# A change to a kernel

A Trainium2 kernel in Tile for eight cores. Each change is traced through the code before it is run; then its result is given, and at the end why.

## The inputs

From the reference program:

~~~python
kernel_name = 'mk_prb_d1_jaxref_r8_58298f'
_drawn_inputs = setup_float32
def setup_float32(seed: int=0):
    np.random.seed(seed)
    _w = jnp.asarray
    def _L0_attn_setup():
        import jax, jax.numpy as jnp
        import numpy as np
        N_HEAD = 16
        key = jax.random.key(0)
        k1, k2, k3, k4, k5 = jax.random.split(key, 5)
        B, T, C = (8, 256, 128)
        hs = C // N_HEAD
        return {'ids': jax.random.normal(k1, (B, T, C), dtype=jnp.float32), 'qkv_w': jax.random.normal(k2, (3 * hs, C), dtype=jnp.float32) * C ** (-0.5), 'qkv_b': jax.random.normal(k3, (3 * hs,), dtype=jnp.float32) * 0.02, 'proj_w': jax.random.normal(k4, (C, C), dtype=jnp.float32) * C ** (-0.5), 'proj_b': jax.random.normal(k5, (C,), dtype=jnp.float32) * 0.02}
    _L0_attn_in = _L0_attn_setup()
    def _L0_ffn_setup():
        import jax, jax.numpy as jnp
        import numpy as np
        B, T, D, FF, E, TOP_K = (4, 256, 128, 512, 8, 2)
        key = jax.random.key(0)
        k0, k1, k2, k3 = jax.random.split(key, 4)
        x = jax.random.normal(k0, (B, T, D), dtype=jnp.float32)
        router_w = jax.random.normal(k1, (E, D), dtype=jnp.float32) * D ** (-0.5)
        w1 = jax.random.normal(k2, (E, D, FF), dtype=jnp.float32) * D ** (-0.5)
        w2 = jax.random.normal(k3, (E, FF, D), dtype=jnp.float32) * FF ** (-0.5)
        return {'x': x, 'router_w': router_w, 'w1': w1, 'w2': w2}
    _L0_ffn_in = _L0_ffn_setup()
    _d = {'L0_attn_ids': _L0_attn_in['ids'], 'L0_attn_qkv_w': _L0_attn_in['qkv_w'], 'L0_attn_qkv_b': _L0_attn_in['qkv_b'], 'L0_attn_proj_w': _L0_attn_in['proj_w'], 'L0_attn_proj_b': _L0_attn_in['proj_b'], 'L0_ffn_router_w': _L0_ffn_in['router_w'], 'L0_ffn_w1': _L0_ffn_in['w1'], 'L0_ffn_w2': _L0_ffn_in['w2']}
    _x0 = _d['L0_attn_ids']
    _d['L0_attn_ids'] = jax.random.normal(jax.random.fold_in(jax.random.key(0), 1), (16, 256, 128), dtype=_x0.dtype)
    del _x0
    return _d
def setup_float32(seed=0):
    import zlib
    import numpy as np
    out = dict(_drawn_inputs(seed))
    spreads = {}
    factors = {'L0_attn_proj_b': 198.065,
     'L0_ffn_router_w': 8.0,
     'L0_ffn_w1': 7.826,
     'L0_ffn_w2': 7.146,
     'L0_attn_qkv_b': 2.726}
    for name, (base, spread) in spreads.items():
        noise = np.random.default_rng([zlib.crc32(name.encode()), seed]).standard_normal(out[name].shape)
        drawn = base * np.exp(spread * noise) if base else spread * noise
        out[name] = jnp.asarray(drawn.astype(out[name].dtype))
    for name, factor in factors.items():
        out[name] = (out[name] * factor).astype(out[name].dtype)
    return out
def setup_inputs():
    return {k: jnp.asarray(v).astype(jnp.bfloat16) for k, v in setup_float32(0).items()}
~~~

## The kernel

This version passes the check below.

~~~python
import numpy as np
import ml_dtypes
import concourse.bass as bass
from concourse import mybir
BF = mybir.dt.bfloat16
F32 = mybir.dt.float32
ALU = mybir.AluOpType
ACTF = mybir.ActivationFunctionType
AX = mybir.AxisListType
ET = mybir.EngineType
def input_shard_spec():
    return {"L0_attn_ids": (None, ("core_a", "core_b", "hbm"), None)}
def _consts():
    P = 128
    i = np.arange(P)
    b = np.arange(16)
    c1 = np.zeros((P, 288))
    c1[:, 0:128] = np.eye(P)
    c2 = c1[:, 128:]
    c2[:, 0:16] = (i % 16)[:, None] < b[None, :]
    c2[:, 16:32] = (i % 16)[:, None] == b[None, :]
    c2[:, 32:48] = (i // 8)[:, None] == b[None, :]
    c2[:, 48:52] = (i // 32)[:, None] == np.arange(4)[None, :]
    c2[:, 64:128] = np.broadcast_to((1024.0 * np.arange(8))[:, None], (8, 8)).reshape(64)
    def blk(n):
        return i[:, None] // n == i[None, :] // n
    cb = np.concatenate([
        blk(32) & (i[:, None] <= i[None, :]),
        blk(8) & (i[:, None] < i[None, :]),
        i[:, None] >= i[None, :],
        np.broadcast_to(np.arange(1, 65), (P, 64)),
    ], axis=1)
    perm = np.zeros((P, 2, 2, P), np.float32)
    for h in range(2):
        for u in range(2):
            perm[:, h, u, :] = 2 * i[:, None] + u - 128 * h == i[None, :]
    c3 = np.zeros((8, P, 9), np.float32)
    for pid in range(8):
        c3[pid, :, 0] = i // 16 < pid
        c3[pid, :, 1:9] = np.arange(8) < pid
    return (c1.astype(ml_dtypes.bfloat16), cb.astype(ml_dtypes.bfloat16), c3,
            perm.reshape(P, 512).astype(ml_dtypes.bfloat16))
def kernel(tc, ins, outs):
    nc = tc.nc
    x, out = ins["L0_attn_ids"], outs[0]
    qkv_w, qkv_b = ins["L0_attn_qkv_w"], ins["L0_attn_qkv_b"]
    proj_w, proj_b = ins["L0_attn_proj_w"], ins["L0_attn_proj_b"]
    rw, w1, w2 = ins["L0_ffn_router_w"], ins["L0_ffn_w1"], ins["L0_ffn_w2"]
    c1_np, cb_np, c3_np, perm_np = _consts()
    perm_d = nc.inline_tensor(perm_np, name="perm_d")
    cb_d = nc.inline_tensor(cb_np, name="cb_d")
    c1_d = nc.inline_tensor(c1_np, name="c1_d")
    c3_d = nc.inline_tensor(c3_np, name="c3_d")
    with (
        tc.sbuf_pool(name="sb", bufs=1) as sb,
        tc.sbuf_pool(name="hp", bufs=6) as hp,
        tc.psum_pool(name="pu", bufs=2) as pu,
        tc.psum_pool(name="py", bufs=2) as py,
        tc.psum_pool(name="ps", bufs=1) as ps,
        tc.psum_pool(name="pm", bufs=1) as pm,
        tc.manual_schedule(engines={ET.PE, ET.Activation, ET.DVE, ET.SP, ET.Pool}),
    ):
        xs = sb.tile([128, 4, 128], BF, name="xs")
        c12 = sb.tile([128, 288], BF, name="c12")
        ident, c2 = c12[:, 0:128], c12[:, 128:288]
        cb = sb.tile([128, 448], BF, name="cb")
        perm = sb.tile([128, 2, 2, 128], BF, name="perm")
        xsd = sb.tile([128, 2, 128], BF, name="xsd")
        c3 = sb.tile([128, 9], F32, name="c3")
        wsm = sb.tile([8, 4, 128], BF, name="wsm")
        pw = sb.tile([128, 128], BF, name="pw")
        w8a = sb.tile([128, 128], BF, name="w8a")
        nc.gpsimd.memset(w8a[:], 0.0)
        qb = sb.tile([1, 24], BF, name="qb")
        w1s = sb.tile([128, 8, 512], BF, name="w1s")
        w2s = sb.tile([128, 8, 512], BF, name="w2s")
        call = sb.tile([128, 8], BF, name="call")
        sall = sb.tile([128, 8, 8], F32, name="sall")
        every = [sb.tile([64, 16, 128], BF, name=f"every{t}") for t in range(2)]
        every.append(sb.tile([128, 8, 256], BF, name="every2"))
        nc.sync.dma_start(out=xs[:].rearrange("p t c -> p (t c)"),
                          in_=x[:, :, :].rearrange("b (q t) c -> (b q) (t c)", t=4))
        nc.sync.dma_start(out=c12[:], in_=c1_d[:, :])
        pid = nc.scalar.partition_id()
        nc.scalar.dma_start(out=c3[:], in_=c3_d[bass.ds(pid, 1), :, :].rearrange("o p f -> p (o f)"))
        nc.sync.dma_start(out=wsm[:, 3, :], in_=rw[:, :])
        nc.sync.dma_start(out=wsm[:, 0:3, :], in_=qkv_w[:, :].rearrange("(g r) c -> r g c", g=3))
        def load_w1(e):
            nc.sync.dma_start(out=w1s[:, e, :], in_=w1[e, :, :])
        def load_w2(e):
            nc.sync.dma_start(out=w2s[:, e, :], in_=w2[e, :, :].rearrange("(p k) d -> p (k d)", k=4))
        load_w1(0)
        load_w1(1)
        load_w2(0)
        nc.sync.dma_start(out=qb[:], in_=qkv_b[None, :])
        load_w2(1)
        load_w1(2)
        nc.sync.dma_start(out=cb[:], in_=cb_d[:, :])
        nc.sync.dma_start(out=pw[:], in_=proj_w[:, :])
        load_w1(3)
        load_w2(2)
        nc.sync.dma_start(out=w8a[8:9, :], in_=proj_b[None, :])
        load_w2(3)
        load_w1(4)
        load_w2(4)
        nc.sync.dma_start(out=perm[:].rearrange("p h u m -> p (h u m)"), in_=perm_d[:, :])
        load_w1(5)
        load_w2(5)
        xq = x[:, :, :].rearrange("b (q t) c -> (b q) t c", t=4)
        for h in range(2):
            nc.sync.dma_start(out=xsd[:, h, :], in_=xq[64 * h:64 * h + 64, 0:2, :])
        for e in (6, 7):
            load_w1(e)
            load_w2(e)
        bdi, bd8, low, slot = cb[:, 0:128], cb[:, 128:256], cb[:, 256:384], cb[:, 384:448]
        thr = c2[:, 64:128].rearrange("p (c e) -> p c e", c=8)
        eps = sb.tile([128, 1], F32, name="eps")
        nc.vector.memset(eps[:], 1e-5)
        ones = sb.tile([128, 256], BF, name="ones")
        nc.vector.memset(ones[:], 1.0)
        junk = sb.tile([128, 1], F32, name="junk")
        nc.scalar.activation(junk[:], eps[:], ACTF.Sqrt)
        zz = sb.tile([128, 8], F32, name="zz")
        nc.vector.memset(zz[:], 0.0)
        cx = sb.tile([128, 8], BF, name="cx")
        nc.vector.memset(cx[:], 0.0)
        cum = sb.tile([128, 4, 9], F32, name="cum")
        nc.vector.memset(cum[:], 0.0)
        ohT = sb.tile([128, 512], BF, name="ohT")
        vt = sb.tile([128, 4, 128], BF, name="vt")
        kr = sb.tile([128, 512], BF, name="kr")
        w8b = sb.tile([128, 128], BF, name="w8b")
        spre = sb.tile([128, 128], BF, name="spre")
        warm = pu.tile([128, 256], F32, name="warm", tag="up")
        misc = pm.tile([128, 512], F32, name="misc")
        def warm_up(n, w=256):
            for _ in range(n):
                nc.tensor.matmul(warm[:, 0:w], ones[:, 0:128], ones[:, 0:w], start=True, stop=True)
        warm_up(9)
        cc = tc.collective(replica_groups=[list(range(8))],
                           shared_outs=[call[:], sall[:]] + [t_[:] for t_ in every], sems=6)
        with cc as cc:
            st = sb.tile([128, 4, 6], F32, name="st")
            mv = sb.tile([128, 4, 2], F32, name="mv")
            std = sb.tile([128, 2], F32, name="std")
            ve = sb.tile([128, 2], F32, name="ve")
            mhalf = sb.tile([128, 2], F32, name="mhalf")
            nc.gpsimd.memset(mhalf[:], -0.5)
            for z in (vt[:].rearrange("p t c -> p (t c)"), kr[:], w8b[:], spre[:], ohT[:]):
                nc.gpsimd.memset(z, 0.0)
            nc.gpsimd.memset(ohT[0:9, :], 1.0)
            rstd = sb.tile([128, 4], F32, name="rstd")
            xn = sb.tile([128, 4, 128], BF, name="xn")
            xnT = sb.tile([128, 512], BF, name="xnT")
            xn4 = xnT[:].rearrange("c (p t) -> c t p", t=4)
            xnd = xnT[:].rearrange("c (p t) -> c p t", t=4)[:, :, 0:2]
            xT = sb.tile([128, 512], BF, name="xT")
            wTs = sb.tile([128, 4, 8], BF, name="wTs")
            def stats(ts):
                for t in ts:
                    nc.vector.bn_stats(out=st[:, t, :], in_=xs[:, t, :])
            def aggr(ts):
                for t in ts:
                    nc.vector.bn_aggr(out=mv[:, t, :], in_=st[:, t, :])
            def norm(ts):
                for t in ts:
                    nc.vector.tensor_scalar(xn[:, t, :], xs[:, t, :], mv[:, t, 0:1], rstd[:, t:t + 1],
                                            ALU.subtract, ALU.mult)
            def xn_transpose(b):
                xnT_ps = ps.tile([128, 256], BF, name="xnT_ps", tag="ps")
                for t in range(2):
                    nc.tensor.transpose(xnT_ps[:, t * 128:(t + 1) * 128], xn[:, 2 * b + t, :], ident)
                nc.vector.tensor_copy(xn4[:, 2 * b:2 * b + 2, :], xnT_ps[:].rearrange("c (u p) -> c u p", u=2))
            L16 = sb.tile([128, 16], BF, name="L16")
            nc.gpsimd.tensor_scalar(L16[:], c2[:, 16:32], c3[:, 0:1], None, ALU.mult)
            nc.gpsimd.tensor_tensor(L16[:], L16[:], c2[:, 0:16], ALU.add)
            Ls = sb.tile([128, 16, 8], BF, name="Ls")
            nc.gpsimd.tensor_copy(Ls[:], L16[:, :, None].to_broadcast([128, 16, 8]))
            stats((0, 1))
            aggr((0, 1))
            nc.scalar.activation(std[:], mv[:, 0:2, 1], ACTF.Sqrt, bias=eps[:])
            nc.scalar.activation(junk[:], eps[:], ACTF.Gelu)
            stats((2, 3))
            warm_up(3)
            xT_ps = pu.tile([128, 512], BF, name="xT_ps", tag="up")
            for t in range(4):
                nc.tensor.transpose(xT_ps[:, t * 128:(t + 1) * 128], xs[:, t, :], ident)
            warm_up(1)
            wT_ps = py.tile([128, 4, 8], BF, name="wT_ps", tag="y")
            for g in range(4):
                nc.tensor.transpose(wT_ps[:, g, :], wsm[:, g, :], ident[0:8, 0:8])
            warm_up(1, 128)
            nc.vector.reciprocal(rstd[:, 0:2], std[:])
            aggr((2,))
            norm((0, 1))
            nc.vector.tensor_copy(wTs[:], wT_ps[:])
            nc.vector.tensor_copy(xT[:], xT_ps[:])
            xn_transpose(0)
            aggr((3,))
            nc.vector.tensor_scalar(ve[:], mv[:, 2:4, 1], 1e-5, None, ALU.add)
            nc.gpsimd.tensor_tensor(rstd[:, 2:4], ve[:], mhalf[:], ALU.pow)
            wr = sb.tile([128, 2, 128], BF, name="wr")
            nc.gpsimd.tensor_copy(wr[:].rearrange("o g (b d) -> o g b d", b=16),
                                  wTs[:, 0:2, None, :].to_broadcast([128, 2, 16, 8]))
            units = ([((0, e), (1, e)) for e in range(5)] + [((2, e), (2, e + 1)) for e in (0, 2, 4, 6)] +
                     [((0, 5), (0, 6)), ((0, 7), (1, 5)), ((1, 6), (1, 7))])
            last = len(units) - 1
            ups, hs, ys, bank = {}, {}, {}, {}
            slots = sb.tile([128, 64, 16], BF, name="slots")
            nc.gpsimd.tensor_copy(slots[:], slot[:, :, None].to_broadcast([128, 64, 16]))
            xg = [sb.tile([128, 4, 2, 64], BF, name=f"xg{j}") for j in range(2)]
            S = sb.tile([128, 64, 16], BF, name="S")
            wS = [sb.tile([128, 4, 2, 64], BF, name=f"wS{j}") for j in range(2)]
            PT = sb.tile([128, 8, 128], BF, name="PT")
            yb = [sb.tile([128, 2, 128], BF, name=f"yb{j}") for j in range(4)]
            def up(u):
                ups[u] = pu.tile([128, 1024], F32, name="up", tag="up")
                both = units[u][0][1] == units[u][1][1]
                for j, (t, e) in enumerate(units[u][:1] if both else units[u]):
                    w1v = w1s[:, e, :].rearrange("d (p k) -> d k p", k=4)
                    n = 256 if both else 128
                    if both:
                        rhs = xnd
                    elif t < 2:
                        rhs = xnd[:, 64 * t:64 * t + 64, :]
                    else:
                        rhs = xg[e // 4][:, e % 4, :, :].rearrange("d t s -> d (t s)")
                    for k in range(4):
                        o = (j * 4 + k) * n
                        nc.tensor.matmul(ups[u][:, o:o + n], w1v[:, k, :], rhs, start=True, stop=True)
            def gel(u):
                hs[u] = hp.tile([128, 1024], BF, name="h")
                p = ups.pop(u)
                if u == last:
                    nc.scalar.activation(hs[u][:, 0:512], p[:, 0:512], ACTF.Gelu)
                    nc.scalar.activation(hs[u][:, 512:1024], p[:, 512:1024], ACTF.Gelu)
                else:
                    nc.scalar.activation(hs[u][:], p[:], ACTF.Gelu)
            def down(u):
                if u % 2 == 0 or u > 3:
                    bank[0] = py.tile([128, 2, 2, 128], F32, name="y", tag="y")
                ys[u] = bank[0][:, u % 2, :, :]
                y = [ys[u][:, 0, :], ys[u][:, 1, :]]
                if u == last:
                    y2 = ps.tile([128, 128], F32, name="y2", tag="ps")
                    y[1] = y2[:]
                h = hs.pop(u)
                both = units[u][0][1] == units[u][1][1]
                for j, (t, e) in enumerate(units[u]):
                    for k in range(4):
                        o = k * 256 + j * 128 if both else (j * 4 + k) * 128
                        nc.tensor.matmul(y[j], h[:, o:o + 128], w2s[:, e, k * 128:(k + 1) * 128],
                                         start=(k == 0), stop=(k == 3))
                if units[u][0][0] < 2:
                    ys[u] = y
            acc = sb.tile([128, 2, 128], F32, name="acc")
            res = sb.tile([128, 4, 128], BF, name="res")
            W = sb.tile([128, 2, 8], F32, name="W")
            Wd = sb.tile([128, 2, 8], F32, name="Wd")
            at = sb.tile([128, 4, 128], F32, name="at")
            def accum(u):
                if units[u][0][0] == 2:
                    nc.vector.tensor_copy(yb[units[u][0][1] // 2][:], ys.pop(u))
                    return
                for (t, e), y in zip(units[u], ys.pop(u)):
                    w = Wd[:, t, e:e + 1]
                    if e == 0:
                        nc.vector.tensor_scalar(acc[:, t, :], y, w, None, ALU.mult)
                    else:
                        dst = res if e == 7 else acc
                        nc.vector.scalar_tensor_tensor(dst[:, t, :], y, w, acc[:, t, :], ALU.mult, ALU.add)
            def combine(u):
                for j, (_, e) in enumerate(units[u]):
                    for t in range(2):
                        nc.tensor.matmul(cts[t], PT[64 * t:64 * t + 64, e, :], yb[e // 2][64 * t:64 * t + 64, j, :],
                                         start=(e == 0), stop=(e == 7), skip_group_check=True)
            def send(i, t, b0, b1):
                n = 16 if t < 2 else 8
                src = res[:, t, :] if t < 2 else res[:, 2:4, :].rearrange("p u c -> p (u c)")
                dst = every[t][8 * b0:8 * b1, :, :]
                cc.remote_dma_broadcast_einops(dst, src[n * b0:n * b1, :], remote_sem=cc.sems[i],
                                               repeat="R (b i) f -> S (b R) i f", sizes={"i": n})
                cc.wait_inc(cc.sems[i], 16, acquire=[dst])
                ob = 8 * t if t < 2 else 0
                ov = out[ob + b0:ob + b1, :, :].rearrange("b (r q t) c -> (b r) q t c", r=8, t=4)
                ov = ov[:, :, 0:2, :] if t < 2 else ov[:, :, 2:4, :]
                nc.sync.dma_start(out=ov.rearrange("p q t c -> p q (t c)"),
                                  in_=dst.rearrange("p (q t) c -> p q (t c)", q=8))
            lg_ps = misc[:, 0:40].rearrange("p (t e) -> p t e", t=5)
            nc.tensor.matmul(lg_ps[:, 4, :], ones[:, 0:128], wTs[:, 3, :], start=True, stop=True)
            warm_up(1)
            for t in range(4):
                nc.tensor.matmul(lg_ps[:, t, :], xT[:, t * 128:(t + 1) * 128], wTs[:, 3, :],
                                 start=True, stop=True)
            warm_up(1, 128)
            up(0)
            up(1)
            ssum = sb.tile([128, 8], F32, name="ssum")
            nc.vector.tensor_copy(ssum[:], lg_ps[:, 4, :])
            lg = sb.tile([128, 4, 8], F32, name="lg")
            ms = sb.tile([128, 4, 8], F32, name="ms")
            nc.vector.tensor_tensor(ms[:], mv[:, :, 0:1].to_broadcast([128, 4, 8]),
                                    ssum[:, None, :].to_broadcast([128, 4, 8]), ALU.mult)
            nc.vector.tensor_tensor(lg[:], lg_ps[:, 0:4, :], ms[:], ALU.subtract)
            srt = sb.tile([128, 4, 8], F32, name="srt")
            for t in range(4):
                nc.vector.max(out=srt[:, t, :], in_=lg[:, t, :])
            dd = sb.tile([128, 4], F32, name="dd")
            nc.vector.tensor_tensor(dd[:], srt[:, :, 0], srt[:, :, 1], ALU.subtract)
            mask = sb.tile([128, 4, 8], BF, name="mask")
            nc.vector.tensor_tensor(mask[:], lg[:], srt[:, :, 1:2].to_broadcast([128, 4, 8]), ALU.is_ge)
            nc.vector.tensor_tensor(dd[:], dd[:], rstd[:], ALU.mult)
            norm((2, 3))
            filler = py.tile([128, 256], F32, name="filler", tag="y")
            def fill(n):
                for _ in range(n):
                    nc.tensor.matmul(filler[:], ones[:, 0:128], ones[:], start=True, stop=True)
            fill(3)
            cnt_ps = misc[0:16, 40:48]
            for t in range(4):
                nc.tensor.matmul(cnt_ps, c2[:, 32:48], mask[:, t, :],
                                 start=(t == 0), stop=(t == 3))
            cnt = sb.tile([16, 8], BF, name="cnt")
            nc.vector.tensor_copy(cnt[:], cnt_ps)
            cc.remote_dma_broadcast_einops(call[:], cnt[:], remote_sem=cc.sems[0], repeat="R b e -> S (R b) e")
            cc.wait_inc(cc.sems[0], 16, acquire=[call[:]])
            th = sb.tile([128, 4], F32, name="th")
            gel(0)
            nc.scalar.activation(th[:], dd[:], ACTF.Tanh, scale=0.5)
            gel(1)
            up(2)
            gel(2)
            xn_transpose(1)
            qbr = sb.tile([1, 2, 128], BF, name="qbr")
            nc.gpsimd.tensor_copy(qbr[:].rearrange("o g (b d) -> o g b d", b=16),
                                  qb[:, 0:16].rearrange("o (g d) -> o g d", g=2)[:, :, None, :]
                                  .to_broadcast([1, 2, 16, 8]))
            m1 = sb.tile([128, 4, 8], F32, name="m1")
            nc.vector.tensor_tensor(m1[:], lg[:], srt[:, :, 0:1].to_broadcast([128, 4, 8]), ALU.is_ge)
            kv4 = misc[:, 64:128].rearrange("p (t c) -> p t c", t=4)
            nc.tensor.matmul(kv4, ones[0:1, 0:128], qb[:, None, 8:24].to_broadcast([1, 4, 16]),
                             start=True, stop=False, skip_group_check=True)
            for t in range(4):
                nc.tensor.matmul(kv4[:, t, :], xnT[:, t * 128:(t + 1) * 128], wTs[:, 1:3, :],
                                 start=False, stop=(t == 3), skip_group_check=True)
            for g in range(2):
                nc.tensor.matmul(misc[:, 128 + g:129 + g], qbr[:, g, :], ones[0:1, 0:1], start=True, stop=True,
                                 skip_group_check=True)
            k_ps = ps.tile([128, 512], F32, name="k_ps", tag="ps")
            nc.tensor.matmul(k_ps[:], wr[:, 1, :], xnT[:], start=True, stop=True)
            up(3)
            nc.vector.scalar_tensor_tensor(m1[:], m1[:], 2.0, mask[:], ALU.mult, ALU.subtract)
            nc.vector.tensor_copy(vt[:, :, 0:8], kv4[:, :, 8:16])
            kx = sb.tile([128, 4, 4, 8], BF, name="kx")
            nc.vector.tensor_tensor(kx[:], kv4[:, :, None, 0:8].to_broadcast([128, 4, 4, 8]),
                                    c2[:, None, 48:52, None].to_broadcast([128, 4, 4, 8]), ALU.mult)
            qkb = sb.tile([128, 2], F32, name="qkb")
            nc.vector.tensor_copy(qkb[:], misc[:, 128:130])
            nc.scalar.activation(kr[0:8, :], k_ps[0:8, :], ACTF.Identity, bias=qkb[0:8, 1:2])
            gel(3)
            st_ps = misc[:, 136:144]
            for t in range(4):
                nc.tensor.matmul(st_ps[32 * t:32 * t + 32, :], kx[:, t, :, :], vt[:, t, 0:8],
                                 start=True, stop=True)
            wt = sb.tile([128, 4, 8], F32, name="wt")
            nc.vector.scalar_tensor_tensor(wt[:], m1[:], 0.5, th[:, :, None].to_broadcast([128, 4, 8]),
                                           ALU.mult, ALU.mult)
            nc.vector.scalar_tensor_tensor(wt[:], mask[:], 0.5, wt[:], ALU.mult, ALU.add)
            nc.vector.tensor_tensor_scan(cx[:, 1:8], call[:, 0:7], zz[:, 0:7], 0.0, ALU.add, ALU.add)
            pos_ps = misc[:, 144:176].rearrange("p (t e) -> p t e", t=4)
            def pos_mm(t0, t1, lhsT, rhs, start=False):
                if len(rhs.shape) == 2:
                    rhs = rhs[:, None, :].to_broadcast([128, t1 - t0, 8])
                nc.tensor.matmul(pos_ps[:, t0:t1, :], lhsT, rhs, start=start, stop=False, skip_group_check=True)
            for t in range(4):
                pos_mm(0, 4, bd8, mask[:, t, :], t == 0)
            for t in range(3):
                pos_mm(t + 1, 4, ident, mask[:, t, :])
            pos_mm(0, 4, Ls[:].rearrange("p b i -> p (b i)"), call[:])
            nc.tensor.matmul(pos_ps, ones[:, 0:128], cx[:, None, :].to_broadcast([128, 4, 8]),
                             start=False, stop=True, skip_group_check=True)
            with nc.allow_low_precision("bf16 weights feed a bf16 matmul"):
                nc.vector.reduce_sum(w8b[:, 0:8], pw[:].rearrange("c (h d) -> c d h", d=8), axis=AX.X)
            stt = sb.tile([128, 8], F32, name="stt")
            nc.vector.tensor_copy(stt[:], st_ps)
            cc.remote_dma_broadcast_einops(sall[:], stt[:], remote_sem=cc.sems[1], repeat="R p f -> S p R f")
            cc.wait_inc(cc.sems[1], 16, acquire=[sall[:]])
            ge = [sb.tile([128, 2, 8, 8], F32, name=f"ge{j}") for j in range(2)]
            for t in (2, 0):
                nc.vector.tensor_tensor(ge[t // 2][:], pos_ps[:, t:t + 2, None, :].to_broadcast([128, 2, 8, 8]),
                                        thr[:, None, :, :].to_broadcast([128, 2, 8, 8]), ALU.is_ge)
            for t in (2, 0):
                nc.vector.tensor_tensor(ge[t // 2][:], ge[t // 2][:],
                                        wt[:, t:t + 2, None, :].to_broadcast([128, 2, 8, 8]), ALU.mult)
            for t in (2, 0):
                nc.vector.reduce_sum(cum[:, t:t + 2, 0:8], ge[t // 2][:], axis=AX.X)
            Wb = sb.tile([128, 2, 8], BF, name="Wb")
            nc.vector.tensor_tensor(W[:], cum[:, 2:4, 0:8], cum[:, 2:4, 1:9], ALU.subtract)
            nc.vector.tensor_tensor(Wb[:], cum[:, 0:2, 0:8], cum[:, 0:2, 1:9], ALU.subtract)
            cm = sb.tile([128, 8, 2], BF, name="cm")
            nc.vector.tensor_scalar(cm[:], W[:].rearrange("p t c -> p c t"), 0.0, None, ALU.is_gt)
            down(0)
            up(4)
            q_ps = ps.tile([128, 512], F32, name="q_ps", tag="ps")
            nc.tensor.matmul(q_ps[:], wr[:, 0, :], xnT[:], start=True, stop=True)
            rk_ps = misc[:, 192:208]
            nc.tensor.matmul(rk_ps, low, cm[:].rearrange("p c t -> p (c t)"), start=True, stop=True)
            wd_ps = misc[:, 176:192].rearrange("p (h e) -> p h e", h=2)
            for h in range(2):
                for u in range(2):
                    nc.tensor.matmul(wd_ps[:, h, :], perm[:, h, u, :], Wb[:, u, :], start=(u == 0), stop=(u == 1))
            down(1)
            qr = sb.tile([128, 512], BF, name="qr")
            nc.scalar.activation(qr[:], q_ps[:], ACTF.Identity, bias=qkb[:, 0:1])
            qx = sb.tile([128, 512], BF, name="qx")
            nc.gpsimd.tensor_tensor(qx[:].rearrange("p (b i) -> p b i", b=16),
                                    qr[:].rearrange("p (b i) -> p b i", b=16),
                                    c2[:, 32:48, None].to_broadcast([128, 16, 32]), ALU.mult)
            gel(4)
            rv = sb.tile([128, 16], BF, name="rv")
            nc.vector.tensor_tensor(rv[:], rk_ps, cm[:].rearrange("p c t -> p (c t)"), ALU.mult)
            nc.vector.tensor_tensor(S[:], slots[:], rv[:, None, :].to_broadcast([128, 64, 16]), ALU.is_equal)
            Sv = S[:].rearrange("p s (c t) -> p c t s", t=2)
            for j in range(2):
                nc.gpsimd.tensor_tensor(wS[j][:], Sv[:, 4 * j:4 * j + 4, :, :],
                                        W[:, :, 4 * j:4 * j + 4].rearrange("p t c -> p c t")[:, :, :, None]
                                        .to_broadcast([128, 4, 2, 64]), ALU.mult)
            nc.vector.tensor_copy(Wd[:], wd_ps)
            y0 = ys.pop(0)
            for t in range(2):
                nc.scalar.activation(acc[:, t, :], y0[t], ACTF.Copy, scale=Wd[:, t, 0:1])
            sm = sb.tile([128, 8, 8], F32, name="sm")
            nc.vector.tensor_tensor(sm[:], sall[:], c3[:, 1:9, None].to_broadcast([128, 8, 8]), ALU.mult)
            with nc.allow_low_precision("bf16 state feeds a bf16 matmul"):
                nc.vector.reduce_sum(spre[:, 0:8], sm[:].rearrange("p r v -> p v r"), axis=AX.X)
            accum(1)
            down(2)
            xg_ps = pu.tile([128, 8, 2, 64], F32, name="xg_ps", tag="up")
            for c in (0, 4):
                for t in range(2):
                    nc.tensor.matmul(xg_ps[:, c:c + 4, t, :], xn[:, 2 + t, :], Sv[:, c:c + 4, t, :],
                                     start=True, stop=True, skip_group_check=True)
            for j in range(2):
                nc.scalar.copy(xg[j][:], xg_ps[:, 4 * j:4 * j + 4, :, :])
            wei_ps = ps.tile([128, 4, 128], F32, name="wei_ps", tag="ps")
            for t in range(4):
                nc.tensor.matmul(wei_ps[:, t, :], kr[:, t * 128:(t + 1) * 128], qr[:, t * 128:(t + 1) * 128],
                                 start=True, stop=True)
            down(3)
            wei = sb.tile([128, 4, 128], BF, name="wei")
            nc.vector.tensor_tensor(wei[:], wei_ps[:], bdi[:, None, :].to_broadcast([128, 4, 128]), ALU.mult)
            down(4)
            up(5)
            gel(5)
            accum(2)
            w8_ps = ps.tile([128, 128], BF, name="w8_ps", tag="ps")
            nc.tensor.transpose(w8_ps[:], w8b[:], ident)
            nc.vector.tensor_copy(w8a[0:8, :], w8_ps[0:8, :])
            accum(3)
            accum(4)
            oh_ps = ps.tile([128, 512], F32, name="oh_ps", tag="ps")
            nc.tensor.matmul(oh_ps[:], spre[:], qx[:], start=True, stop=False, skip_group_check=True)
            for t in range(4):
                nc.tensor.matmul(oh_ps[:, t * 128:(t + 1) * 128], vt[:, t, :], wei[:, t, :],
                                 start=False, stop=(t == 3), skip_group_check=True)
            oh_ps = oh_ps[0:8, :]
            oh3 = oh_ps.rearrange("v (p t) -> v p t", t=4)
            nc.scalar.copy(ohT[0:8, 0:256].rearrange("v (p u) -> v p u", u=2), oh3[:, :, 0:2])
            nc.scalar.copy(ohT[0:8, 256:512].rearrange("v (u p) -> v u p", u=2),
                           oh3[:, :, 2:4].rearrange("v p u -> v u p"))
            up(6)
            gel(6)
            down(5)
            accum(5)
            at_ps = ps.tile([128, 4, 128], F32, name="at_ps", tag="ps")
            for t in range(4):
                nc.tensor.matmul(at_ps[:, t, :], ohT[:, t * 128:(t + 1) * 128], w8a[:], start=True, stop=True)
            nc.vector.tensor_tensor(at[:, 0:2, :], at_ps[:, 0:2, :], xsd[:], ALU.add)
            nc.vector.tensor_tensor(at[:, 2:4, :], at_ps[:, 2:4, :], xs[:, 2:4, :], ALU.add)
            up(7)
            gel(7)
            down(6)
            accum(6)
            pt_ps = ps.tile([128, 8, 128], BF, name="pt_ps", tag="ps")
            for c in range(8):
                nc.tensor.transpose(pt_ps[:, c, :], wS[c // 4][:, c % 4, :, :].rearrange("p t s -> p (t s)"), ident)
            up(8)
            gel(8)
            nc.vector.tensor_copy(PT[:], pt_ps[:])
            down(7)
            accum(7)
            nc.vector.tensor_tensor(acc[:], acc[:], at[:, 0:2, :], ALU.add)
            up(9)
            gel(9)
            down(8)
            accum(8)
            up(10)
            gel(10)
            ct_ps = ps.tile([128, 128], F32, name="ct_ps", tag="ps")
            cts = [ct_ps[:], misc[:, 384:512]]
            for u in range(5, 9):
                combine(u)
            for t in range(2):
                nc.vector.tensor_tensor(res[:, 2 + t, :], cts[t], at[:, 2 + t, :], ALU.add)
            send(2, 2, 0, 16)
            down(9)
            accum(9)
            up(11)
            gel(11)
            down(10)
            accum(10)
            send(3, 0, 0, 8)
            down(11)
            accum(11)
            send(4, 1, 0, 4)
            send(5, 1, 4, 8)
~~~

## The check

Each version is built for the chip and then run in the instruction-level simulator with its race detector on. The run must end, and the outputs must be finite and agree with the reference within bounds. A version can fail by a data race, a semaphore race, a deadlock, NaN or inf, wrong values, a read of memory that it has not written, or a refusal by the build. The simulator fills memory that was never written with NaN and refuses most reads of bytes that still belong to an earlier tile. Tile gives a tile its slot at its first write; tiles of one tag take their slots in the order in which the code first writes them, while other ready work may be reordered; a deadlock over slots is found when the kernel is built.

## Change 1, to the kernel above

~~~diff
--- before.py
+++ after.py
@@ -229,7 +229,7 @@
                         o = (j * 4 + k) * n
                         nc.tensor.matmul(ups[u][:, o:o + n], w1v[:, k, :], rhs, start=True, stop=True)
             def gel(u):
-                hs[u] = hp.tile([128, 1024], BF, name="h")
+                hs[u] = hp.tile([128, 1024], BF, name="h", tag="h")
                 p = ups.pop(u)
                 if u == last:
                     nc.scalar.activation(hs[u][:, 0:512], p[:, 0:512], ACTF.Gelu)
@@ -429,10 +429,14 @@
             y0 = ys.pop(0)
             for t in range(2):
                 nc.scalar.activation(acc[:, t, :], y0[t], ACTF.Copy, scale=Wd[:, t, 0:1])
+            most = sb.tile([1, 1], F32, name="most")
+            nc.vector.reduce_max(most[:], rk_ps[0:1, :], axis=AX.X)
+            over = sb.tile([1, 1], mybir.dt.int32, name="over")
             sm = sb.tile([128, 8, 8], F32, name="sm")
             nc.vector.tensor_tensor(sm[:], sall[:], c3[:, 1:9, None].to_broadcast([128, 8, 8]), ALU.mult)
             with nc.allow_low_precision("bf16 state feeds a bf16 matmul"):
                 nc.vector.reduce_sum(spre[:, 0:8], sm[:].rearrange("p r v -> p v r"), axis=AX.X)
+            nc.vector.tensor_scalar(over[:], most[:], 30.0, None, ALU.is_gt)
             accum(1)
             down(2)
             xg_ps = pu.tile([128, 8, 2, 64], F32, name="xg_ps", tag="up")
@@ -477,6 +481,25 @@
                 nc.tensor.matmul(at_ps[:, t, :], ohT[:, t * 128:(t + 1) * 128], w8a[:], start=True, stop=True)
             nc.vector.tensor_tensor(at[:, 0:2, :], at_ps[:, 0:2, :], xsd[:], ALU.add)
             nc.vector.tensor_tensor(at[:, 2:4, :], at_ps[:, 2:4, :], xs[:, 2:4, :], ALU.add)
+            full = nc.values_load(over[0:1, 0:1], engines=[ET.PE, ET.Activation, ET.DVE], min_val=0, max_val=1,
+                                  skip_runtime_bounds_check_because="over is 0 or 1")
+            with tc.If(full > 0):
+                for t in range(2):
+                    for e in range(8):
+                        f_ps = pu.tile([128, 4, 128], F32, name="f_ps", tag="up")
+                        fh = hp.tile([128, 4, 128], BF, name="fh", tag="h")
+                        fy = py.tile([128, 128], F32, name="fy", tag="y")
+                        w1v = w1s[:, e, :].rearrange("d (p k) -> d k p", k=4)
+                        for k in range(4):
+                            nc.tensor.matmul(f_ps[:, k, :], w1v[:, k, :], xn4[:, 2 + t, :], start=True, stop=True)
+                        nc.scalar.activation(fh[:], f_ps[:], ACTF.Gelu)
+                        for k in range(4):
+                            nc.tensor.matmul(fy[:], fh[:, k, :], w2s[:, e, k * 128:(k + 1) * 128],
+                                             start=(k == 0), stop=(k == 3))
+                        nc.vector.scalar_tensor_tensor(at[:, 2 + t, :], fy[:], W[:, t, e:e + 1], at[:, 2 + t, :],
+                                                       ALU.mult, ALU.add)
+                for j in range(2):
+                    nc.vector.memset(wS[j][:], 0.0)
             up(7)
             gel(7)
             down(6)
~~~

### Trace

**Step 1. Hunks in order.**
- Hunk 1 gives `hs[u]` the explicit tag `"h"` in `hp` (6 slots).
- Hunk 2 adds `most` (fp32 `[1,1]`) from `rk_ps[0:1, :]`, which is `misc` columns 192..207, and `over` (int32 `[1,1]`).
- Hunk 3 adds `values_load` of `over` on PE, Activation and DVE. It then adds an `If` holding 16 trips that take tiles of tags `up`, `h` and `y`, update `at[:, 2:4, :]`, and zero `wS`.

No collective semaphore and no `cc` call is touched.

**Step 2. Is `rk_ps[0:1, :]` the count it claims to be?**
The producer is `nc.tensor.matmul(rk_ps, low, cm...)`. The third block of `cb` is `i[:, None] >= i[None, :]`, so output row m sums `cm[k]` over k >= m. Row 0 is therefore the total per (expert, tile), 16 columns, the reduction input being `[1,16]` and the output `[1,1]`.

The values are counts up to 128, exact in fp32. VectorE may read PSUM. `misc` is one bank which PE also writes (`wd_ps`, later `cts[1]`); Tile orders same-bank accesses of two engines. Columns 192..207 are not written again: `cts[1]` is 384:512 and `wd_ps` is 176:192. A `start=True` elsewhere in the bank clears bits and not data, as the Trainium skill's PSUM page states, so the counts survive.

**Step 3. Is `over` legal and ready?**
`tensor_scalar(over[:], most[:], 30.0, None, ALU.is_gt)` has fp32 input and int32 output, giving 0 or 1. Two DVE instructions stand between it and `most`, and the dependency through `most` is a tracked tile access in any case. `values_load` reads `over[0:1, 0:1]`, also tracked. The bounds 0..1 hold.

**Step 4. Is the branch taken, and does 30 instead of 64 matter?**
`slots` covers ranks 1..64. In `cm` each core has two tiles of 128 tokens with two choices each, hence 256 choices over 8 expert columns, mean 32 per column if none coincide. The maximum of 16 counts is likely above 30, so the branch probably runs. The threshold is below 64, so every overflow is caught; the cost is only that the branch runs where it need not. The branch result must then equal the normal route.

**Step 5. Is the arithmetic of the branch the same sum?**
Take t=0, e=0. `w1v[:, k, :]` is `[128 d, 128 p]`, with FF index 4p+k. `xn4[:, 2, :]` is `[128 c, 128 tokens]`, written by `xn_transpose(1)` after `norm((2, 3))`. `f_ps[:, k, :]` is `[p, token]`. `fh[:, k, :]` as lhsT with `w2s[:, 0, k*128:(k+1)*128]`, whose rows are also 4p+k, gives `[token, d]`. It is scaled by `W[:, 0, 0:1]`, whose source is `cum[:, 2, ...]`, tile 2.

A middle trip, t=1, e=0, uses `xn4[:, 3, :]`, `W[:, 1, 0:1]` and `at[:, 3, :]`. The last, t=1, e=7, uses `w1s[:, 7, :]` and `w2s[:, 7, :]`, whose loads come last on SP but are issued before this point and do not depend on it. The partition order matches `at[:, 2:4, :]`, which adds `xs[:, 2:4, :]`. The weighted sum over all experts is the intended one, and zero weights drop unused experts.

**Step 6. Is the normal route added a second time?**
The branch ends with `nc.vector.memset(wS[j][:], 0.0)` for both j. The transposes that read `wS` into `pt_ps` come after the `If`, and `PT` is copied from `pt_ps`. With the branch taken `PT` is zero, so `combine` yields zero provided `yb` is finite. `yb[0..3]` are written by `accum(5)` to `accum(8)` from finite products. `res[:, 2 + t, :]` then equals `at` alone. The Pool writes of `wS` precede the memset and are tracked. No double count.

**Step 7. Accumulation flags and operands.**
Each `f_ps[:, k, :]` is a complete group with `start` and `stop` both true; 4 x 128 fp32 is one bank. Clearing bits there harms no open group. `fy` is 512 bytes per partition, alone in its slot, with one group over k. `scalar_tensor_tensor` takes one PSUM tensor (`fy`) and one SBUF tensor (`at`), and `W` as an fp32 pointer scalar: legal. The memset is bf16 into SBUF.

**Step 8. PSUM slots.**
The `up` slot stays 2 banks (1024 fp32), times 2; `y` 1 bank times 2; `ps` 1; `pm` 1: 8 banks, unchanged. At the `If`, `up(6)` has been read by `gel(6)`, so both `up` slots can be free. `down(5)` opened a `y` tile and `accum(5)` read it; `accum(4)` read the one before. The 16 `f_ps` and 16 `fy` alternate, each read inside its own trip. Nothing needs an event after the `If`.

**Step 9. Does the `h` tag lock up?**
At the `If`, `gel(6)` has made `hs[6]`, and its reader `down(6)` stands after the block. `hs[5]` was read by `down(5)`. So one of six slots is held. If slots went strictly round, `hs[6]` is tile 6 in slot 0; the sixteen `fh` are tiles 7..22, and tile 12 would want slot 0, whose release comes after the `If`: a cycle. But allocation is from a free pool, not a ring. `fh` 0..4 take five slots, and `fh` 5 takes one freed by the down matmuls of an earlier trip. Five usable slots suffice. This closes on allocation from the pool and remains the most delicate place.

**Step 10. Engines and control flow.**
Inside the block are matmuls (PE), Gelu (Activation), and `scalar_tensor_tensor` and memset (DVE): exactly the three engines given to `values_load`. Pool and SP issue nothing there. Cores may branch differently, but no remote write or `cc.wait_inc` is inside, so peers only wait longer. How the builder joins semaphore counts of a skipped block is not printed; Tile owns those semaphores. ScalarE's Gelu was already in use.

**Step 11. Race on `at` and SBUF growth.**
`at[:, 2:4, :]` is written by DVE, updated by DVE in the block, and read by DVE for `res`, with tracked dependencies. Growth is two tiny tiles; the total needs no sum.

**Step 12. Weighing.**
No certain fault was found. The riskiest new access is the rotation of `fh` through tag `h` while `hs[6]` is live, closed by `hp` having `bufs=6` and free-pool allocation. A slot cycle or a build refusal of the conditional block is the residual risk. The forecast is a pass.

Verdict before the run: it passes the check (chance of passing: 69 in 100).

### Result

The version deadlocked.

~~~text
concourse.bass_interp.DeadlockException: Deadlock detected!
Tile fh_551 (needed by I-549, BassTileConditionalBlock from kernel.py::486) is waiting for a slot of tag 'h' of pool 'hp' (bufs=6); only 1 of that tag's slots is held (by h_525), but this control-flow block can't start until as many are free as its body uses.
If the tiles on a line above must be live at the same time, raise bufs= for their tag or give some of them another tag.
Core 0, ins I-761, InstMatmult from kernel.py::230 deadlocked waiting for instruction I-549, BassTileConditionalBlock from kernel.py::486 to start in instruction I-761
Core 0, ins I-761, InstMatmult from kernel.py::230 deadlocked waiting for instruction I-748, InstMatmult from kernel.py::494 to start in instruction I-761
Core 0, ins I-762, InstMatmult from kernel.py::230 deadlocked waiting for instruction I-761, InstMatmult from kernel.py::230 to start in instruction I-762
Core 0, ins I-762, InstMatmult from kernel.py::230 deadlocked waiting for instruction I-748, InstMatmult from kernel.py::494 to start in instruction I-762
Core 0, ins I-763, InstMatmult from kernel.py::230 deadlocked waiting for instruction I-761, InstMatmult from kernel.py::230 to start in instruction I-763
Core 0, ins I-764, InstMatmult from kernel.py::230 deadlocked waiting for instruction I-748, InstMatmult from concourse/kerne
~~~

## Trying a fix

The message names fh_551, needed by I-549, the conditional block, in tag 'h' of 'hp' with bufs=6. One slot is held, by h_525, and the block starts only when as many slots are free as its body uses. The body makes 2 x 8 = 16 `fh` tiles, likely claiming all six slots; five are free. `gel(6)` filled the held tile before the `If`, but its reader `down(6)` follows `up(7)`, which waits for I-549. The line `fh = hp.tile(..., tag="h")` closes this cycle. Step 9 wrongly let five slots suffice. A repair must give `fh` slots free at entry; its own tag does so without moving `down(6)` and its `y` tile. Tags `up` and `y` have their readers, `gel(6)` and `accum(5)`, before the block. The last line is cut.

~~~diff
--- before.py
+++ after.py
@@ -488,5 +488,5 @@
                     for e in range(8):
                         f_ps = pu.tile([128, 4, 128], F32, name="f_ps", tag="up")
-                        fh = hp.tile([128, 4, 128], BF, name="fh", tag="h")
+                        fh = hp.tile([128, 4, 128], BF, name="fh", tag="fh")
                         fy = py.tile([128, 128], F32, name="fy", tag="y")
                         w1v = w1s[:, e, :].rearrange("d (p k) -> d k p", k=4)
~~~

Nothing outside the block uses tag `fh`, so all six of its slots are free at entry, while `hs[6]` keeps its own until `down(6)`. The new slots take 6 x 1024 bytes per partition, small beside the SBUF room left. Both `up` slots and both `y` slots have finished readers by then. A fault in the branch's control flow or values that the deadlock hid remains possible, but the traced sums agree, so a pass is likelier. Chance of passing: 80 in 100.

The patched version passed the check.

The pass confirms that giving `fh` its own tag closes the slot cycle; the patched version was not run on a chip. The two runs together also show that the block asks for six slots for its 16 `fh` tiles: with five free it could not start, and with six it did. The pass does not show whether the branch was taken. The patch cures the fault for the check and keeps the change whole, giving up 6 x 1024 bytes of SBUF per partition. Writing `down(6)` and `accum(6)` before the `If` is another place to mend, untested.

## Why change 1 failed

The rule comes from the message: a control-flow block "can't start until as many are free as its body uses". The demand is met before entry, so a release between two trips inside the body does not count towards it.

Before the change no block stood in the program. Each `hs[u]` then waited only for the release of one slot, and six slots covered the few tiles whose `down(u)` was still to come.

On a chip. The build stops while the instructions are being ordered, so no program exists and nothing reaches a chip.

The trace in hindsight. Step 9 wrote down a cycle through `hs[6]`, whose release comes after the `If`, and then dismissed it: "But allocation is from a free pool, not a ring". It assumed that slots are handed out trip by trip inside the block, and step 12 repeats this when it calls the risk "closed by `hp` having `bufs=6` and free-pool allocation".

Three printed facts showed the risk before the run: 16 takes of tag `h` in one body against `bufs=6`, `hs[6]` live at the `If`, and `down(6)` written after it. Since an `If` is scheduled as one unit, `down(6)` cannot move inside to free the slot.

Step 8 used the same trip-by-trip reasoning for `up` and `y`. There no live tile is held over the block, and the patched version passes with both tags still in the body.

Step 4's mean of 32 is right, but its count is loosely stated: each tile gives 256 choices over 8 columns, so two give 512 over 16. Whether the branch is taken does not affect the build.

To carry over. When an `If` body takes rotating tiles from a tag, check that as many slots of the tag as the body takes, at most `bufs`, can be free before the block starts, without any release by an instruction that must come after it (here `tc.manual_schedule` fixes the written order); do not count on reuse between trips inside the body to lower that demand.
